# A change to a kernel

A Trainium2 kernel in raw Bass. Each change is traced through the code before it is run; then its result is given, and at the end why.

## The inputs

From the reference program:

~~~python
kernel_name = 'mk_decoder_preln_d1_seqx_r4_a886c4'
~~~

The reference program's inputs, by name, type and shape:

~~~text
x: float32 [4, 1024, 256]
ctx_1024: float32 [4, 77, 256]
L0_attn_WQ: float32 [256, 256]
L0_attn_WK: float32 [256, 256]
L0_attn_WO: float32 [256, 256]
L0_attn_Winv: float32 [256, 256]
L0_attn_U_b: float32 [256, 64]
L0_attn_V_b: float32 [256, 64]
L0_attn_W_b: float32 [256, 64]
L0_attn_bias_b: float32 [256]
L0_attn_U_t: float32 [256, 64]
L0_attn_V_t: float32 [256, 64]
L0_attn_W_t: float32 [256, 64]
L0_attn_X_t: float32 [256, 64]
L0_attn_bias_t: float32 [256]
L0_attn_alpha_bi: float32 []
L0_attn_alpha_tri: float32 []
L0_xattn_q_w: float32 [256, 256]
L0_xattn_k_w: float32 [256, 256]
L0_xattn_norm_w: float32 [256]
L0_xattn_gate_w: float32 [256, 256]
L0_xattn_gate_b: float32 [256]
L0_ffn_w_gate: float32 [704, 256]
L0_ffn_w_up: float32 [704, 256]
L0_ffn_w_down: float32 [256, 704]
~~~

## The kernel

This version passes the check below. Parts that the changes do not touch are left out, as marked.

~~~python
from contextlib import ExitStack
import concourse.bass as bass
from concourse import mybir
F32 = mybir.dt.float32
F32R = mybir.dt.float32r
BF16 = mybir.dt.bfloat16
I32 = mybir.dt.int32
ALU = mybir.AluOpType
ACT = mybir.ActivationFunctionType
AX = mybir.AxisListType
P = 128
LN_EPS = 1e-5
RMS_EPS = 1e-6
QBLOCK = 16
FP4_TOP = 6.0
SCALE_FLOOR = 1e-12
TIE_DOWN = 1.0 + 2.0 ** -22
EXPONENT_BITS = 0x7F800000
ROUNDER = 1.5 * 2.0 ** 22
MASKED = -1.0e30
START = 1
def decoder_layer(nc, x, ctx_in, WQ, WK, WO, Winv, U_b, V_b, W_b, bias_b, U_t, V_t, W_t, X_t, bias_t,
                  alpha_bi, alpha_tri, q_w, k_w, norm_w, gate_w, gate_b, w_gate, w_up, w_down, out):
    B, S, D = x.shape
    C = ctx_in.shape[1]
    R = U_b.shape[1]
    I = w_gate.shape[0]
    KD = D // P
    TPB = S // P
    NT = B * TPB
    HALF = TPB // 2
    HTOK = HALF * P
    KI = -(-I // P)
    ILAST = I - (KI - 1) * P
    CH = I // 2
    XB = D // QBLOCK
    HB = I // QBLOCK
    CTX0 = P - C
    SCALE = float(D) ** -0.5
    assert D == 2 * P and HTOK == 512 and R == 64 and CH <= 512 and C <= P and CH % QBLOCK == 0
    chunks = [[list(range(c, min(c + 4, i + 2))) for c in range(0, i + 2, 4)] for i in range(TPB)]
    chunk0 = [sum(len(c) for c in chunks[:i]) for i in range(TPB + 1)]
    CPB = chunk0[TPB]
    with ExitStack() as ctx:
        def sb(name, shape, dt=F32):
            return ctx.enter_context(nc.sbuf_tensor(name, shape, dt))
        def sem(name):
            return ctx.enter_context(nc.semaphore(name))
# ... lines 49 to 53 left out
        inv_count = sb("inv_count", [P, TPB])
# ... lines 55 to 70 left out
        gate_row = sb("gate_row", [P, D])
        ctx_rows = sb("ctx_rows", [C, B, D])
        inner = sb("inner", [P, KD, 2 * R])
        gwT = sb("gwT", [P, KD, D])
        proj_w = sb("proj_w", [P, KD, 6 * R])
        out_w1 = sb("out_w1", [P, D])
        out_w2 = sb("out_w2", [R + 1, D])
        att_w = sb("att_w", [P, KD, D])
        ctxT = sb("ctxT", [P, KD, B * C])
        ctx_keys = sb("ctx_keys", [P, KD, B * C])
        X = sb("X", [P, NT, D])
# ... lines 82 to 90 left out
        bi = sb("bi", [P, S])
        tri = sb("tri", [R + 1, S])
        st2 = sb("st2", [P, HALF, 6])
        mv2 = sb("mv2", [P, TPB, 2])
        sm = sb("sm", [P, 8, TPB])
        nrm = sb("nrm", [P, HALF, D])
        nT = sb("nT", [P, KD, S])
        tT = sb("tT", [P, KD, S])
        V = sb("V", [P, TPB, D])
        hid = sb("hid", [P, TPB, D])
        gz = sb("gz", [P, 2, D])
# ... lines 102 to 115 left out
        RAW = 2 * KI * D + KD * I
        RPB = RAW // B
        RBLK = RPB // QBLOCK
# ... lines 119 to 147 left out
        ps = ctx.enter_context(nc.psum_tensor("ps", [P, 8, 512], F32))
        flat = ps[:, :, :].rearrange("p b n -> p (b n)")
        w_in = [sem(f"w_in{k}") for k in range(6)]
# ... lines 151 to 158 left out
        s_proj, s_used, s_z, s_tri0, s_tri = (sem(n) for n in ("proj", "proj_used", "zE_ready", "tri0_ready", "tri_ready"))
        s_y, s_x1, s_st2, s_mv2, s_fac, s_fc = (sem(n) for n in ("y_ready", "x1_ready", "st2_s", "mv2_s", "factors", "factor_steps"))
        s_n, s_hid, s_v, s_base, s_t2, s_nT, s_tt, s_tT = (sem(n) for n in ("n_ready", "hid_ready", "V_ready", "base_ready", "t2", "nT_ready", "tt", "tT_ready"))
        s_g, s_gz, s_th = (sem(n) for n in ("gate_ready", "gz_ready", "th_ready"))
        s_S, s_mx, s_nb, s_exp, s_pt, s_pT, s_pv = (sem(n) for n in ("logits", "max_s", "nbias_s", "exp_done", "pt", "pT_ready", "pv"))
# ... lines 164 to 179 left out
        def rows(w):
            return w.rearrange("(j p) n -> p j n", p=P)
# ... lines 182 to 184 left out
            def load(k, *pairs):
                for dst, src in pairs:
                    sp.dma_start(dst, src, allow_slow_non_contiguous=len(src.shape) == 2 and src.shape[1] <= KD).then_inc(w_in[k], 16)
# ... lines 188 to 211 left out
        def _(pool):
# ... lines 213 to 215 left out
            def after(ins):
                ins.then_inc(s_pc, 1)
                steps[0] += 1
                pool.wait_ge(s_pc, steps[0])
# ... lines 220 to 233 left out
            def rstd_half(q, h):
                c = slice(h * HALF, (h + 1) * HALF)
                pool.wait_ge(s_mv1, q + 1)
                g.tensor_tensor(rstd1[:, c], mv[:, c, 1], powers[:, 0, 0:HALF], ALU.add).then_inc(s_ve1, 1)
                pool.wait_ge(s_ve1, q + 1)
                g.tensor_tensor(rstd1[:, c], rstd1[:, c], powers[:, 2, 0:HALF], ALU.pow).then_inc(s_rs1, 1)
            def z_half(q, h):
                pool.wait_ge(s_used, 5 * q + 4)
                if h or not isinstance(q, int) or q:
                    pool.wait_ge(s_tri, q)
                g.tensor_tensor(zE[:], scanE[:], inv_row[:, h * HTOK:(h + 1) * HTOK],
                                ALU.mult).then_inc(s_z, 1)
            def factors_half(b, h):
                q = b * 2 + h
                c = slice(h * HALF, (h + 1) * HALF)
                pool.wait_ge(s_mv2, q + 1)
                var = mv2[:, c, 1]
                seq = [
                    (sm[:, 0, c], var, powers[:, 0, 0:HALF], ALU.add),
                    (sm[:, 1, c], sm[:, 0, c], powers[:, 2, 0:HALF], ALU.pow),
                    (sm[:, 2, c], sm[:, 1, c], sm[:, 1, c], ALU.mult),
                    (sm[:, 3, c], sm[:, 2, c], var, ALU.mult),
                    (sm[:, 4, c], sm[:, 3, c], powers[:, 1, 0:HALF], ALU.add),
                    (sm[:, 5, c], sm[:, 4, c], powers[:, 2, 0:HALF], ALU.pow),
                    (sm[:, 6, c], sm[:, 4, c], powers[:, 3, 0:HALF], ALU.pow),
                    (sm[:, 7, c], sm[:, 1, c], sm[:, 5, c], ALU.mult),
                ]
                for k, (o, a, w, op) in enumerate(seq):
                    g.tensor_tensor(o, a, w, op).then_inc(s_fc, 1)
                    pool.wait_ge(s_fc, q * len(seq) + (k + 1))
                g.sem_inc(s_fac, 1)
            def values_half(b, h):
                q = b * 2 + h
                pool.wait_ge(s_n, q + 1)
                pool.wait_ge(s_pv, START + b * TPB)
                for i in range(h * HALF, (h + 1) * HALF):
                    last = g.tensor_tensor(V[:, i, :], nrm[:, i % HALF, :], norm_row[:], ALU.mult)
                last.then_inc(s_v, 1)
                pool.wait_ge(s_hid, q + 1)
                for i in range(h * HALF, (h + 1) * HALF):
                    last = g.tensor_tensor(X[:, b * TPB + i, :], X[:, b * TPB + i, :], hid[:, i, :], ALU.add)
                last.then_inc(s_base, 1)
            def wait_apart(col, sem_, value):
                pool.wait_ge(sem_, value)
                g.tensor_tensor(pool_carrier[:, col:col + 1], powers[:, 0, 0:1], powers[:, 1, 0:1], ALU.add)
            def raw_quarter(b):
                part = raw[:, bass.ds(b * RPB, RPB)] if not isinstance(b, int) else raw[:, b * RPB:(b + 1) * RPB]
                blk = part.rearrange("p (b k) -> p b k", k=QBLOCK)
                wide = lambda k: wsc[:, k, :].unsqueeze(2).broadcast_to([P, RBLK, QBLOCK])
                wait_apart(0, s_wsc, b + 1)
                g.tensor_tensor(blk, blk, wide(3), ALU.mult).then_inc(s_wy, 1)
                wait_apart(1, s_wm, b + 1)
                g.tensor_tensor(part, part, wm[:], ALU.add).then_inc(s_ws, 1)
                wait_apart(2, s_ws, b * 2 + 1)
                g.tensor_tensor(part, part, wm[:], ALU.subtract).then_inc(s_ws, 1)
                wait_apart(3, s_ws, b * 2 + 2)
                g.tensor_tensor(blk, blk, wide(1), ALU.mult).then_inc(s_wq, 1)
            def batch(b, more):
                for h in range(2):
                    factors_half(b, h)
                    if h == 0:
                        pool.wait_ge(w_in[3], 16 * 6)
                    values_half(b, h)
                if more:
                    for h in range(2):
                        rstd_half(b * 2 + (2 + h), h)
                        z_half(b * 2 + (2 + h), h)
                raw_quarter(b)
            pool.wait_ge(prep_v, 1)
            for h in range(2):
                rstd_half(h, h)
                z_half(h, h)
            with pool.Fori(0, B - 1) as b:
                batch(b, True)
            batch(B - 1, False)
            pool.wait_ge(s_mv3, NT)
            g.tensor_tensor(rstd3[:, 0, :], mv3[:, :, 1], powers[:, 0, :], ALU.add).then_inc(s_r3, 1)
            pool.wait_ge(s_r3, 1)
            g.tensor_tensor(rstd3[:, 0, :], rstd3[:, 0, :], powers[:, 2, :], ALU.pow).then_inc(s_r3, 1)
            def round_x(m):
                pool.wait_ge(s_xm, m + 1)
                g.tensor_tensor(xy, xy, xm, ALU.add).then_inc(s_xa, 1)
                pool.wait_ge(s_xa, m + 1)
                g.tensor_tensor(xy, xy, xm, ALU.subtract).then_inc(s_xr, 1)
                pool.wait_ge(s_xr, m + 1)
                if not (isinstance(m, int) and m == 0):
                    pool.wait_ge(s_t3, m)
                g.tensor_tensor(xq.rearrange("p (b k) -> p b k", k=QBLOCK), xy.rearrange("p (b k) -> p b k", k=QBLOCK),
                                xs[:, 1, :].unsqueeze(2).broadcast_to([P, XB, QBLOCK]), ALU.mult).then_inc(s_xq, 1)
            def round_h(n):
                pool.wait_ge(s_hm, n + 1)
                if not (isinstance(n, int) and n == 0):
                    pool.wait_ge(s_hq, n)
                g.tensor_tensor(ht, hy, hm, ALU.add).then_inc(s_ht, 1)
                pool.wait_ge(s_ht, n + 1)
                g.tensor_tensor(ht, ht, hm, ALU.subtract).then_inc(s_hr, 1)
            round_x(0)
# ... lines 331 to 339 left out
        def _(act):
            a = nc.scalar
            for s_ in (s_exp, s_pT, s_hqT):
                a.sem_inc(s_, START)
            def xnT_half(q, h):
                for j in range(2):
                    act.wait_ge(s_t1, q * 2 + (j + 1))
                    act.wait_ge(s_proj, q * 5)
                    a.activation(xnT[:, :, j * 2 * P:(j + 1) * 2 * P],
                                 ps[:, 6 + j, :].rearrange("p (k n) -> p k n", k=KD), ACT.Copy).then_inc(s_xnT, 1)
            def nT_pair(b, j):
                act.wait_ge(s_t2, START + b * 4 + (j + 1))
                a.activation(nT[:, :, j * 2 * P:(j + 1) * 2 * P],
                             ps[:, 4 + j % 2, :].rearrange("p (k n) -> p k n", k=KD), ACT.Copy).then_inc(s_nT, 1)
            def tT_half(b, h):
                for m in range(KD):
                    act.wait_ge(s_tt, b * 4 + (h * 2 + m + 1))
                    a.activation(tT[:, m, h * HTOK:(h + 1) * HTOK], ps[:, m, :], ACT.Copy).then_inc(s_tT, 1)
            def gate_tile(b, i):
                act.wait_ge(s_gz, b * TPB + (i + 1))
                a.activation(th[:, i, :], gz[:, i % 2, :], ACT.Tanh, scale=0.5).then_inc(s_th, 1)
            def exp_tile(b, i):
                n = b * TPB + i
                act.wait_ge(s_nb, n + 1)
                if i >= 2:
                    act.wait_ge(s_pt, b * CPB + chunk0[i - 1])
                L = (i + 2) * P
                a.activation(prob[:, i % 2, CTX0:L], flat[:, CTX0:L], ACT.Exp, bias=nbias[:, i:i + 1],
                             scale=SCALE, accum_out=rsum[:, i:i + 1]).then_inc(s_exp, 1)
            def turn_tile(b, i):
                if i >= 2:
                    act.wait_ge(s_pv, START + b * TPB + (i - 1))
                for c, blocks in enumerate(chunks[i]):
                    k = chunk0[i] + c
                    act.wait_ge(s_pt, b * CPB + (k + 1))
                    bank, m0, m = 3 + k % 2, blocks[0], len(blocks)
                    if m0 == 0:
                        a.activation(probT[0:C, i % 2, 0, :], ps[0:C, bank, 0:P], ACT.Copy)
                        last = a.activation(probT[:, i % 2, 1:m, :], ps[:, bank, P:m * P], ACT.Copy)
                    else:
                        last = a.activation(probT[:, i % 2, m0:m0 + m, :], ps[:, bank, 0:m * P], ACT.Copy)
                    last.then_inc(s_pT, 1)
            def batch(b, more):
                nT_pair(b, 0)
                nT_pair(b, 1)
                tT_half(b, 0)
                for i in range(HALF):
                    gate_tile(b, i)
                nT_pair(b, 2)
                nT_pair(b, 3)
                tT_half(b, 1)
                for i in range(HALF, TPB):
                    gate_tile(b, i)
                for i in range(TPB + 1):
                    if i < TPB:
                        exp_tile(b, i)
                    if i:
                        turn_tile(b, i - 1)
                    if more and i in (0, 2):
                        xnT_half(b * 2 + (2 + i // 2), i // 2)
            act.wait_ge(prep_mm, 2)
            a.activation(woT, ps[:, 1, :].rearrange("p (j n) -> p j n", j=KD), ACT.Copy).then_inc(prep_ev, 1)
            act.wait_ge(prep_mm, 3)
            a.activation(gwT[:], ps[:, 2, :].rearrange("p (j n) -> p j n", j=KD), ACT.Copy).then_inc(prep_ev, 1)
            act.wait_ge(prep_mm, 6)
            a.activation(ctxT[:, 0, :], ps[:, 5, 0:B * C], ACT.Copy)
            a.activation(ctxT[:, 1, :], ps[:, 6, 0:B * C], ACT.Copy).then_inc(prep_ev, 1)
            act.wait_ge(prep_mm, 7)
            for m in range(KD):
# ... lines 409 to 411 left out
            a.activation(out_w1[:], ps[:, 2, 0:D], ACT.Copy)
            a.activation(out_w2[:], ps[0:R + 1, 3, 0:D], ACT.Copy).then_inc(prep_ev, 1)
            act.wait_ge(prep_mm, 9)
            for m in range(KD):
# ... lines 416 to 432 left out
            def norm3(m, u):
                act.wait_ge(s_neg, 1)
                if m not in (0, 1) if isinstance(m, int) else True:
                    act.wait_ge(s_xy, m - 1)
                at = (lambda k: rstd3[:, k, m:m + 1]) if isinstance(m, int) else (lambda k: rstd3[:, k, bass.ds(m, 1)])
                a.activation(xh[u], X[:, m, :], ACT.Identity, bias=at(1), scale=at(0)).then_inc(s_xh, 1)
            def x_high(m, u):
                act.wait_ge(s_t3, m + 1)
                a.activation(xq_h[:, u, :, :], ps[:, 4, 0:KD * P].rearrange("p (k n) -> p k n", k=KD),
                             ACT.Copy).then_inc(s_xqT, 1)
            def down_turn(n):
                act.wait_ge(s_th2, n + 1)
                act.wait_ge(s_dn, START + n)
                a.activation(hqT[:, 0:4, :], ps[:, 5, :].rearrange("p (k n) -> p k n", n=P), ACT.Copy)
                a.activation(hqT[:, 4, :], ps[:, 6, 0:P], ACT.Copy)
                a.activation(hqT[0:ILAST, 5, :], ps[0:ILAST, 6, P:2 * P], ACT.Copy).then_inc(s_hqT, 1)
            def silu(n, c, first=False):
                act.wait_ge(s_gu, n * 2 + (c + 1))
                if not first:
                    act.wait_ge(s_h, n * 2 - (1 - c))
                a.activation(sg[:, c * CH:(c + 1) * CH], ps[:, c, 0:CH], ACT.Silu).then_inc(s_sg, 1)
# ... lines 454 to 478 left out
        def _(pe):
# ... lines 480 to 534 left out
            last.then_inc(prep_mm, 1)
            def t1_half(q, h):
                pe.wait_ge(s_xn, q + 1)
                pe.wait_ge(s_used, q * 5)
                for j in range(2):
                    for k in range(KD):
                        for t in range(2):
                            last = turn(ps[:, 6 + j, (k * 2 + t) * P:(k * 2 + t + 1) * P],
                                        xn[:, j * 2 + t, k * P:(k + 1) * P], ident[:])
                    last.then_inc(s_t1, 1)
            def proj_half(q, h):
                tiles = [(P, lambda k: proj_w[:, k, 0:2 * R]), (P, lambda k: proj_w[:, k, 2 * R:4 * R]),
                         (R, lambda k: proj_w[:, k, 4 * R:5 * R]), (R, lambda k: xt[:, k, :]),
                         (R, lambda k: proj_w[:, k, 5 * R:6 * R])]
                pe.wait_ge(s_xnT, q * 2 + 2)
                for t, (m, w_) in enumerate(tiles):
                    if t >= 2:
                        pe.wait_ge(s_used, q * 5 + (t - 1))
                    for k in range(KD):
                        last = mm(ps[0:m, 6 + t % 2, :], w_(k), xnT[:, k, :], start=(k == 0), stop=(k == KD - 1))
                    last.then_inc(s_proj, 1)
            def y_tile(b, i):
                if i == 0:
                    pe.wait_ge(s_tri, b * 2 + 2)
                    pe.wait_ge(s_exp, START + b * TPB)
                    pe.wait_ge(s_pT, START + b * CPB)
                if i >= 4:
                    pe.wait_ge(s_x1, b * TPB + (i - 3))
                c = slice(i * P, (i + 1) * P)
                mm(ps[:, i % 4, 0:D], bi[:, c], out_w1[:], start=True, stop=False)
                mm(ps[:, i % 4, 0:D], tri[:, c], out_w2[:], start=False, stop=True).then_inc(s_y, 1)
            def t2_pair(b, j):
                pe.wait_ge(s_n, b * 2 + (j // 2 + 1))
                if j == 1:
                    pe.wait_ge(s_d, START + b * TPB)
                if j >= 2:
                    pe.wait_ge(s_nT, b * 4 + (j - 1))
                for k in range(KD):
                    for t in range(2):
                        last = turn(ps[:, 4 + j % 2, (k * 2 + t) * P:(k * 2 + t + 1) * P],
                                    nrm[:, (j * 2 + t) % HALF, k * P:(k + 1) * P], ident[:])
                last.then_inc(s_t2, 1)
            def tt_half(b, h):
                pe.wait_ge(s_nT, b * 4 + (h * 2 + 2))
                if h == 0:
                    pe.wait_ge(s_x1, b * TPB + 6)
                else:
                    pe.wait_ge(s_tT, b * 4 + 2)
                for m in range(KD):
                    for k in range(KD):
                        last = mm(ps[:, m, :], att_w[:, k, m * P:(m + 1) * P], nT[:, k, h * HTOK:(h + 1) * HTOK],
                                  start=(k == 0), stop=(k == KD - 1))
                    last.then_inc(s_tt, 1)
            def gate_tile(b, i):
                if i < 2:
                    pe.wait_ge(s_x1, b * TPB + TPB)
                else:
                    pe.wait_ge(s_gz, b * TPB + (i - 1))
                for k in range(KD):
                    last = mm(ps[:, 2 + i % 2, 0:D], nT[:, k, i * P:(i + 1) * P], gwT[:, k, :],
                              start=(k == 0), stop=(k == KD - 1))
                last.then_inc(s_g, 1)
            def logits_tile(b, i):
                if i == 0:
                    pe.wait_ge(s_tT, b * 4 + 4)
                    pe.wait_ge(s_gz, b * TPB + TPB)
                else:
                    pe.wait_ge(s_exp, START + b * TPB + i)
                q = slice(i * P, (i + 1) * P)
                L = (i + 2) * P
                for k in range(KD):
                    mm(flat[:, CTX0:P], nT[:, k, q], ctx_keys[:, k, bass.ds(b * C, C)] if not isinstance(b, int) else
                       ctx_keys[:, k, b * C:(b + 1) * C], start=(k == 0), stop=(k == KD - 1))
                for lo in range(P, L, 512) if False else [v for v in (P, 512, 1024) if v < L]:
                    hi = min(L, (lo // 512 + 1) * 512)
                    diag = hi == L
                    for k in range(KD):
                        last = mm(flat[:, lo:hi], tT[:, k, q], nT[:, k, lo - P:hi - P], start=(k == 0),
                                  stop=(k == KD - 1 and not diag), skip_group_check=diag)
                    if diag:
                        last = mm(flat[:, L - P:L], ident16[:], causal[:], start=False, stop=True,
                                  skip_group_check=True)
                last.then_inc(s_S, 1)
            def turn_tile(b, i):
                pe.wait_ge(s_exp, START + b * TPB + (i + 1))
                for c, blocks in enumerate(chunks[i]):
                    k = chunk0[i] + c
                    if k >= 2:
                        pe.wait_ge(s_pT, START + b * CPB + (k - 1))
                    for s_, m in enumerate(blocks):
                        if m == 0:
                            last = turn(ps[0:C, 3 + k % 2, 0:P], prob[:, i % 2, CTX0:P], ident[:])
                        else:
                            last = turn(ps[:, 3 + k % 2, s_ * P:(s_ + 1) * P], prob[:, i % 2, m * P:(m + 1) * P], ident[:])
                    last.then_inc(s_pt, 1)
            def pv_tile(b, i):
                if i:
                    pe.wait_ge(s_d, START + b * TPB + i)
                else:
                    pe.wait_ge(s_nT, b * 4 + 4)
                    pe.wait_ge(s_v, START + b * 2 + 2)
                pe.wait_ge(s_pT, START + b * CPB + chunk0[i + 1])
                crow = ctx_rows[:, b, :]
                mm(ps[:, 5, 0:D], probT[0:C, i % 2, 0, :], crow, start=True, stop=False)
                for m in range(1, i + 2):
                    last = mm(ps[:, 5, 0:D], probT[:, i % 2, m, :], V[:, m - 1, :], start=False, stop=(m == i + 1))
                last.then_inc(s_pv, 1)
            def batch(b, more):
                for i in range(HALF):
                    y_tile(b, i)
                t2_pair(b, 0)
                t2_pair(b, 1)
                for i in range(HALF, TPB):
                    y_tile(b, i)
                tt_half(b, 0)
                for i in range(HALF):
                    gate_tile(b, i)
                t2_pair(b, 2)
                t2_pair(b, 3)
                tt_half(b, 1)
                for i in range(HALF, TPB):
                    gate_tile(b, i)
                for i in range(TPB + 1):
                    if i < TPB:
                        logits_tile(b, i)
                    if more and i < 4:
                        (t1_half if i % 2 == 0 else proj_half)(b * 2 + (2 + i // 2), i // 2)
                    if i:
                        turn_tile(b, i - 1)
                        pv_tile(b, i - 1)
            pe.wait_ge(prep_ev, 6)
            for h in range(2):
                t1_half(h, h)
                proj_half(h, h)
            with pe.Fori(0, B - 1) as b:
                batch(b, True)
            batch(B - 1, False)
            for t in range(2 * KD):
# ... lines 673 to 699 left out
            def x_turn(m, first=False):
                pe.wait_ge(s_xq, m + 1)
                if not first:
                    pe.wait_ge(s_lo, m)
                for k in range(KD):
                    last = turn(ps[:, 4, k * P:(k + 1) * P], xq[:, k * P:(k + 1) * P], ident[:])
                last.then_inc(s_t3, 1)
# ... lines 707 to 718 left out
            def h_turn(n, first=False):
                pe.wait_ge(s_hq, n + 1)
                if not first:
                    pe.wait_ge(s_hqT, START + n)
                for k in range(KI):
                    cols = P if k < KI - 1 else ILAST
                    last = turn(ps[0:cols, 5 + k // 4, (k % 4) * P:(k % 4 + 1) * P], hq[:, k * P:k * P + cols], ident[:])
                last.then_inc(s_th2, 1)
            def down(n):
                pe.wait_ge(s_hqT, START + n + 1)
                pe.wait_ge(s_y3, START + n)
                for k in range(KI):
                    rows_ = P if k < KI - 1 else ILAST
                    last = mm(ps[:, 7, 0:D], hqT[0:rows_, k, :], wdT[0:rows_, k, :], start=(k == 0), stop=(k == KI - 1))
                last.then_inc(s_dn, 1)
# ... lines 734 to 758 left out
        def _(ve):
# ... lines 760 to 789 left out
            def wait_apart(sem_, value):
                ve.wait_ge(sem_, value)
                v.memset(carrier[:, carried[0]:carried[0] + 1], 0.0)
                carried[0] += 1
            def norm1_half(b, q, h):
                wait_apart(x_in, b * 16 + 16)
                c0 = h * HALF
                for i in range(c0, c0 + HALF):
                    last = v.bn_stats(st[:, i, :], X[:, b * TPB + i, :])
                last.then_inc(s_st1, 1)
                wait_apart(s_st1, q + 1)
                for i in range(c0, c0 + HALF):
                    last = v.bn_aggr(mv[:, i, :], st[:, i, :])
                last.then_inc(s_mv1, 1)
            def xn_half(b, q, h):
                ve.wait_ge(s_rs1, q + 1)
                ve.wait_ge(s_t1, q * 2)
                for i in range(h * HALF, (h + 1) * HALF):
                    last = v.tensor_scalar(xn[:, i % HALF, :], X[:, b * TPB + i, :], mv[:, i, 0:1], rstd1[:, i:i + 1],
                                           ALU.subtract, ALU.mult)
                last.then_inc(s_xn, 1)
            def sums_half(b, q, h):
                c = slice(h * HTOK, (h + 1) * HTOK)
                def scan(o, part, bank, k):
                    ve.wait_ge(s_proj, q * 5 + k)
                    start = o[:, HTOK - 1:HTOK] if h else 0.0
                    v.tensor_tensor_scan(o[:, :], ones[part, :].broadcast_to([part.stop, HTOK]), ps[part, bank, :], start, ALU.mult,
                                         ALU.add).then_inc(s_used, 1)
                scan(scanA[:, :], slice(0, P), 6, 1)
                ve.wait_ge(s_proj, q * 5 + 2)
                ve.wait_ge(s_used, q * 5 + 1)
                ve.wait_ge(s_y, b * TPB)
                v.tensor_tensor(bi[:, c], scanA[:], ps[:, 7, :], ALU.mult).then_inc(s_used, 1)
                scan(scanD[:, :], slice(0, R), 6, 3)
                if h or not isinstance(q, int) or q:
                    ve.wait_ge(s_z, q)
                scan(scanE[:, :], slice(0, R), 7, 4)
                ve.wait_ge(s_proj, q * 5 + 5)
                v.tensor_tensor(tri0, scanD[:], ps[0:R, 6, :], ALU.mult).then_inc(s_used, 1)
                ve.wait_ge(s_used, q * 5 + 5)
                ve.wait_ge(s_z, q + 1)
                v.tensor_tensor(tri[0:R, c], tri0, zE[:], ALU.mult).then_inc(s_tri, 1)
            def x1_half(b, h):
                q = b * 2 + h
                for i in range(h * HALF, (h + 1) * HALF):
                    n = b * TPB + i
                    ve.wait_ge(s_y, n + 1)
                    v.scalar_tensor_tensor(X[:, n, :], ps[:, i % 4, 0:D], inv_count[:, i:i + 1], X[:, n, :],
                                           ALU.mult, ALU.add).then_inc(s_x1, 1)
                    if i > h * HALF:
                        wait_apart(s_x1, n)
                        v.bn_stats(st2[:, i % HALF - 1, :], X[:, n - 1, :])
                wait_apart(s_x1, b * TPB + (h + 1) * HALF)
                v.bn_stats(st2[:, HALF - 1, :], X[:, b * TPB + ((h + 1) * HALF - 1), :]).then_inc(s_st2, 1)
                wait_apart(s_st2, q + 1)
                for i in range(h * HALF, (h + 1) * HALF):
                    last = v.bn_aggr(mv2[:, i, :], st2[:, i % HALF, :])
                last.then_inc(s_mv2, 1)
            def norm2_half(b, h):
                q = b * 2 + h
                ve.wait_ge(s_fac, q + 1)
                ve.wait_ge(s_t2, START + q * 2)
                ve.wait_ge(s_v, START + q)
                for i in range(h * HALF, (h + 1) * HALF):
                    last = v.tensor_scalar(nrm[:, i % HALF, :], X[:, b * TPB + i, :], mv2[:, i, 0:1], sm[:, 7, i:i + 1],
                                           ALU.subtract, ALU.mult)
                last.then_inc(s_n, 1)
                for i in range(h * HALF, (h + 1) * HALF):
                    last = v.tensor_scalar(hid[:, i, :], X[:, b * TPB + i, :], mv2[:, i, 0:1], sm[:, 1, i:i + 1],
                                           ALU.subtract, ALU.mult)
                last.then_inc(s_hid, 1)
            def gate_tile(b, i):
                ve.wait_ge(s_g, b * TPB + (i + 1))
                if i >= 2:
                    ve.wait_ge(s_th, b * TPB + (i - 1))
                v.scalar_tensor_tensor(gz[:, i % 2, :], ps[:, 2 + i % 2, 0:D], sm[:, 6, i:i + 1], gate_row[:],
                                       ALU.mult, ALU.add).then_inc(s_gz, 1)
            def max_tile(b, i):
                n = b * TPB + i
                ve.wait_ge(s_S, n + 1)
                v.tensor_reduce(mx[:, i:i + 1], flat[:, CTX0:(i + 2) * P], AX.X, ALU.max).then_inc(s_mx, 1)
                ve.wait_ge(s_mx, n + 1)
                v.tensor_scalar(nbias[:, i:i + 1], mx[:, i:i + 1], -SCALE, None, ALU.mult).then_inc(s_nb, 1)
            def mix_tile(b, i):
                n = b * TPB + i
                ve.wait_ge(s_exp, START + n + 1)
                v.reciprocal(rinv[:, i:i + 1], rsum[:, i:i + 1]).then_inc(s_ri, 1)
                ve.wait_ge(s_ri, n + 1)
                ve.wait_ge(s_pv, START + n + 1)
                v.scalar_tensor_tensor(dmix[:, 0, :], ps[:, 5, 0:D], rinv[:, i:i + 1], hid[:, i, :], ALU.mult,
                                       ALU.subtract).then_inc(s_d, 1)
                ve.wait_ge(s_d, START + n + 1)
                ve.wait_ge(s_th, n + 1)
                v.scalar_tensor_tensor(dmix[:, 1, :], th[:, i, :], 1.0, dmix[:, 0, :], ALU.add,
                                       ALU.mult).then_inc(s_e, 1)
                ve.wait_ge(s_e, n + 1)
                ve.wait_ge(s_base, b * 2 + (i // HALF + 1))
                v.scalar_tensor_tensor(X[:, n, :], dmix[:, 1, :], 0.5, X[:, n, :], ALU.mult, ALU.add).then_inc(s_x2, 1)
                wait_apart(s_x2, n + 1)
                v.bn_stats(st3[:], X[:, n, :]).then_inc(s_st3, 1)
                wait_apart(s_st3, n + 1)
                v.bn_aggr(mv3_tile[:], st3[:]).then_inc(s_ag3, 1)
                ve.wait_ge(s_ag3, n + 1)
                v.tensor_copy(mv3[:, n, :], mv3_tile[:]).then_inc(s_mv3, 1)
            def raw_scales(b):
                part = raw[:, bass.ds(b * RPB, RPB)] if not isinstance(b, int) else raw[:, b * RPB:(b + 1) * RPB]
                ve.wait_ge(w_in[5], 16 * 5)
                v.tensor_reduce(wsc[:, 0, :], part.rearrange("p (b k) -> p b k", k=QBLOCK), AX.X, ALU.max,
                                apply_absolute_value=True).then_inc(s_wchain, 1)
                ve.wait_ge(s_wchain, b * 3 + 1)
                v.tensor_scalar(wsc[:, 1, :], wsc[:, 0, :], 1.0 / FP4_TOP, SCALE_FLOOR, ALU.mult, ALU.max)
                v.tensor_scalar(wsc[:, 2, :], wsc[:, 0, :], TIE_DOWN / FP4_TOP, SCALE_FLOOR, ALU.mult,
                                ALU.max).then_inc(s_wchain, 1)
                ve.wait_ge(s_wchain, b * 3 + 2)
                v.reciprocal(wsc[:, 3, :], wsc[:, 2, :]).then_inc(s_wsc, 1)
            def raw_rounder(b):
                part = raw[:, bass.ds(b * RPB, RPB)] if not isinstance(b, int) else raw[:, b * RPB:(b + 1) * RPB]
                ve.wait_ge(s_wy, b + 1)
                v.tensor_scalar(wm[:].bitcast(I32), part.bitcast(I32), EXPONENT_BITS, None,
                                ALU.bitwise_and).then_inc(s_wchain, 1)
                ve.wait_ge(s_wchain, b * 3 + 3)
                v.tensor_scalar(wm[:], wm[:], 1.0, ROUNDER, ALU.max, ALU.mult).then_inc(s_wm, 1)
            def batch(b, more):
                x1_half(b, 0)
                norm2_half(b, 0)
                x1_half(b, 1)
                for i in range(HALF):
                    gate_tile(b, i)
                norm2_half(b, 1)
                for i in range(HALF, TPB):
                    gate_tile(b, i)
                for i in range(TPB + 1):
                    if i < TPB:
                        max_tile(b, i)
                    if more and i < 4:
                        q, h = b * 2 + (2 + i // 2), i // 2
                        if i % 2 == 0:
                            norm1_half(b + 1, q, h)
                            xn_half(b + 1, q, h)
                        else:
                            sums_half(b + 1, q, h)
                    if i:
                        mix_tile(b, i - 1)
                    if i == 4:
                        raw_scales(b)
                    if i == 6:
                        raw_rounder(b)
            for h in range(2):
                norm1_half(0, h, h)
                xn_half(0, h, h)
                sums_half(0, h, h)
            with ve.Fori(0, B - 1) as b:
                batch(b, True)
            batch(B - 1, False)
            ve.wait_ge(s_r3, 2)
# ... lines 945 to 954 left out
            XSTEPS, HSTEPS = 4, 4
            def x_max(m, u):
                ve.wait_ge(s_xh, m + 1)
                v.tensor_reduce(xs[:, 0, :], blk(xh[u]), AX.X, ALU.max, apply_absolute_value=True).then_inc(s_xc, 1)
            def x_scales(m):
                ve.wait_ge(s_xc, m * XSTEPS + 1)
                if not (isinstance(m, int) and m == 0):
                    ve.wait_ge(s_xq, m)
                v.tensor_scalar(xs[:, 1, :], xs[:, 0, :], 1.0 / FP4_TOP, SCALE_FLOOR, ALU.mult, ALU.max)
                v.tensor_scalar(xs[:, 2, :], xs[:, 0, :], TIE_DOWN / FP4_TOP, SCALE_FLOOR, ALU.mult, ALU.max).then_inc(s_xc, 1)
            def x_inverse(m):
                ve.wait_ge(s_xc, m * XSTEPS + 2)
                v.reciprocal(xs[:, 3, :], xs[:, 2, :]).then_inc(s_xc, 1)
            def x_scaled(m, u):
                ve.wait_ge(s_xc, m * XSTEPS + 3)
                v.tensor_tensor(blk(xy), blk(xh[u]), wide(xs[:, 3, :], XB), ALU.mult).then_inc(s_xy, 1)
            def x_exponent(m):
                ve.wait_ge(s_xy, m + 1)
                v.tensor_scalar(xm.bitcast(I32), xy.bitcast(I32), EXPONENT_BITS, None, ALU.bitwise_and).then_inc(s_xc, 1)
            def x_rounder(m):
                ve.wait_ge(s_xc, m * XSTEPS + 4)
                v.tensor_scalar(xm, xm, 1.0, ROUNDER, ALU.max, ALU.mult).then_inc(s_xm, 1)
            def x_low(m, u):
                ve.wait_ge(s_xqT, m + 1)
                v.tensor_tensor(xq_l[:, u, :, :], ps[:, 4, 0:KD * P].rearrange("p (k n) -> p k n", k=KD),
                                xq_h[:, u, :, :].bitcast(F32), ALU.subtract).then_inc(s_lo, 1)
            def h_chunk(n, c):
                ve.wait_ge(s_sg, n * 2 + (c + 1))
                v.tensor_tensor(hh[:, c * CH:(c + 1) * CH], sg[:, c * CH:(c + 1) * CH], ps[:, 2 + c, 0:CH],
                                ALU.mult).then_inc(s_h, 1)
            def h_max(n):
                ve.wait_ge(s_h, n * 2 + 2)
                v.tensor_reduce(hs[:, 0, :], blk(hh), AX.X, ALU.max, apply_absolute_value=True).then_inc(s_hc, 1)
            def h_scales(n, row):
                ve.wait_ge(s_hc, n * HSTEPS + 1)
                v.tensor_scalar(hs[:, row, :], hs[:, 0, :], 1.0 / FP4_TOP, SCALE_FLOOR, ALU.mult, ALU.max)
                v.tensor_scalar(hs[:, 2, :], hs[:, 0, :], TIE_DOWN / FP4_TOP, SCALE_FLOOR, ALU.mult, ALU.max).then_inc(s_hc, 1)
            def h_inverse(n):
                ve.wait_ge(s_hc, n * HSTEPS + 2)
                v.reciprocal(hs[:, 3, :], hs[:, 2, :]).then_inc(s_hc, 1)
            def h_scaled(n, first):
                ve.wait_ge(s_hc, n * HSTEPS + 3)
                if not first:
                    ve.wait_ge(s_ht, n)
                v.tensor_tensor(blk(hy), blk(hh), wide(hs[:, 3, :], HB), ALU.mult).then_inc(s_hy, 1)
            def h_exponent(n, first):
                ve.wait_ge(s_hy, n + 1)
                if not first:
                    ve.wait_ge(s_hr, n)
                v.tensor_scalar(hm.bitcast(I32), hy.bitcast(I32), EXPONENT_BITS, None, ALU.bitwise_and).then_inc(s_hc, 1)
            def h_rounder(n):
                ve.wait_ge(s_hc, n * HSTEPS + 4)
                v.tensor_scalar(hm, hm, 1.0, ROUNDER, ALU.max, ALU.mult).then_inc(s_hm, 1)
            def h_rescaled(n, row, first=False):
                ve.wait_ge(s_hr, n + 1)
                if not first:
                    ve.wait_ge(s_th2, n)
                v.tensor_tensor(blk(hq), blk(ht), wide(hs[:, row, :], HB), ALU.mult).then_inc(s_hq, 1)
            def last_sum(n):
                ve.wait_ge(s_dn, START + n + 1)
                v.tensor_tensor(X[:, n, :], ps[:, 7, 0:D], X[:, n, :], ALU.add).then_inc(s_y3, 1)
# ... lines 1016 to 1061 left out
_INS = ['x', 'ctx_1024', 'L0_attn_WQ', 'L0_attn_WK', 'L0_attn_WO', 'L0_attn_Winv', 'L0_attn_U_b', 'L0_attn_V_b',
# ... lines 1063 to 1065 left out
def kernel(**inputs):
# ... lines 1067 to 1072 left out
    for name in _INS:
# ... lines 1074 to 1077 left out
        args.append(nc.dram_tensor(f"in_{name}_dram", a.shape, _mybir.dt.from_np(a.dtype), kind="ExternalInput").ap())
    shape = tuple(inputs["x"].shape)
    args.append(nc.dram_tensor("out_0_dram", shape, _mybir.dt.float32, kind="ExternalOutput").ap())
# ... lines 1081 to 1084 left out
~~~

## The check

Each version is built for the chip and then run in the instruction-level simulator with its race detector on. The run must end, and the outputs must be finite and agree with the reference within bounds. A version can fail by a data race, a semaphore race, a deadlock, NaN or inf, wrong values, a read of memory that it has not written, or a refusal by the build. The simulator fills memory that was never written with NaN and refuses most reads of bytes that still belong to an earlier tile.

## Change 1, to the kernel above

~~~diff
--- before.py
+++ after.py
@@ -41,6 +41,7 @@
     chunks = [[list(range(c, min(c + 4, i + 2))) for c in range(0, i + 2, 4)] for i in range(TPB)]
     chunk0 = [sum(len(c) for c in chunks[:i]) for i in range(TPB + 1)]
     CPB = chunk0[TPB]
+    GATES = [[0, 1], [], [2, 3], [4, 5], [], [6, 7], [], [], []]
     with ExitStack() as ctx:
         def sb(name, shape, dt=F32):
             return ctx.enter_context(nc.sbuf_tensor(name, shape, dt))
@@ -289,20 +290,24 @@
                 wait_apart(3, s_ws, b * 2 + 2)
                 g.tensor_tensor(blk, blk, wide(1), ALU.mult).then_inc(s_wq, 1)
             def batch(b, more):
-                for h in range(2):
-                    factors_half(b, h)
-                    if h == 0:
-                        pool.wait_ge(w_in[3], 16 * 6)
-                    values_half(b, h)
+                factors_half(b, 1)
+                values_half(b, 1)
                 if more:
-                    for h in range(2):
-                        rstd_half(b * 2 + (2 + h), h)
-                        z_half(b * 2 + (2 + h), h)
+                    rstd_half(b * 2 + 2, 0)
+                    z_half(b * 2 + 2, 0)
+                    rstd_half(b * 2 + 3, 1)
                 raw_quarter(b)
+                if more:
+                    z_half(b * 2 + 3, 1)
+                    factors_half(b + 1, 0)
+                    values_half(b + 1, 0)
             pool.wait_ge(prep_v, 1)
             for h in range(2):
                 rstd_half(h, h)
                 z_half(h, h)
+            factors_half(0, 0)
+            pool.wait_ge(w_in[3], 16 * 6)
+            values_half(0, 0)
             with pool.Fori(0, B - 1) as b:
                 batch(b, True)
             batch(B - 1, False)
@@ -350,11 +355,11 @@
             def nT_pair(b, j):
                 act.wait_ge(s_t2, START + b * 4 + (j + 1))
                 a.activation(nT[:, :, j * 2 * P:(j + 1) * 2 * P],
-                             ps[:, 4 + j % 2, :].rearrange("p (k n) -> p k n", k=KD), ACT.Copy).then_inc(s_nT, 1)
+                             ps[:, 4 + j, :].rearrange("p (k n) -> p k n", k=KD), ACT.Copy).then_inc(s_nT, 1)
             def tT_half(b, h):
                 for m in range(KD):
                     act.wait_ge(s_tt, b * 4 + (h * 2 + m + 1))
-                    a.activation(tT[:, m, h * HTOK:(h + 1) * HTOK], ps[:, m, :], ACT.Copy).then_inc(s_tT, 1)
+                    a.activation(tT[:, m, h * HTOK:(h + 1) * HTOK], ps[:, 6 * h + m, :], ACT.Copy).then_inc(s_tT, 1)
             def gate_tile(b, i):
                 act.wait_ge(s_gz, b * TPB + (i + 1))
                 a.activation(th[:, i, :], gz[:, i % 2, :], ACT.Tanh, scale=0.5).then_inc(s_th, 1)
@@ -383,20 +388,20 @@
                 nT_pair(b, 0)
                 nT_pair(b, 1)
                 tT_half(b, 0)
-                for i in range(HALF):
-                    gate_tile(b, i)
-                nT_pair(b, 2)
-                nT_pair(b, 3)
-                tT_half(b, 1)
-                for i in range(HALF, TPB):
-                    gate_tile(b, i)
                 for i in range(TPB + 1):
                     if i < TPB:
                         exp_tile(b, i)
+                    if i == 1:
+                        nT_pair(b, 2)
+                        nT_pair(b, 3)
+                    if i == 2:
+                        tT_half(b, 1)
+                    if more and i in (3, 5):
+                        xnT_half(b * 2 + (2 + (i - 3) // 2), (i - 3) // 2)
                     if i:
                         turn_tile(b, i - 1)
-                    if more and i in (0, 2):
-                        xnT_half(b * 2 + (2 + i // 2), i // 2)
+                    for t in GATES[i]:
+                        gate_tile(b, t)
             act.wait_ge(prep_mm, 2)
             a.activation(woT, ps[:, 1, :].rearrange("p (j n) -> p j n", j=KD), ACT.Copy).then_inc(prep_ev, 1)
             act.wait_ge(prep_mm, 3)
@@ -535,7 +540,10 @@
             last.then_inc(prep_mm, 1)
             def t1_half(q, h):
                 pe.wait_ge(s_xn, q + 1)
-                pe.wait_ge(s_used, q * 5)
+                if h:
+                    pe.wait_ge(s_used, q * 5)
+                elif not isinstance(q, int):
+                    pe.wait_ge(s_tT, q * 2)
                 for j in range(2):
                     for k in range(KD):
                         for t in range(2):
@@ -553,59 +561,59 @@
                     for k in range(KD):
                         last = mm(ps[0:m, 6 + t % 2, :], w_(k), xnT[:, k, :], start=(k == 0), stop=(k == KD - 1))
                     last.then_inc(s_proj, 1)
-            def y_tile(b, i):
-                if i == 0:
-                    pe.wait_ge(s_tri, b * 2 + 2)
-                    pe.wait_ge(s_exp, START + b * TPB)
-                    pe.wait_ge(s_pT, START + b * CPB)
-                if i >= 4:
-                    pe.wait_ge(s_x1, b * TPB + (i - 3))
-                c = slice(i * P, (i + 1) * P)
-                mm(ps[:, i % 4, 0:D], bi[:, c], out_w1[:], start=True, stop=False)
-                mm(ps[:, i % 4, 0:D], tri[:, c], out_w2[:], start=False, stop=True).then_inc(s_y, 1)
+            def y_half(b, h):
+                pe.wait_ge(s_tri, b * 2 + (h + 1))
+                if h == 0:
+                    pe.wait_ge(s_used, b * 10 + 10)
+                else:
+                    pe.wait_ge(s_x1, b * TPB + HALF)
+                for i in range(h * HALF, (h + 1) * HALF):
+                    c = slice(i * P, (i + 1) * P)
+                    o = ps[:, 6 + i % HALF // 2, (i % 2) * D:(i % 2 + 1) * D]
+                    mm(o, bi[:, c], out_w1[:], start=True, stop=False)
+                    mm(o, tri[:, c], out_w2[:], start=False, stop=True).then_inc(s_y, 1)
             def t2_pair(b, j):
                 pe.wait_ge(s_n, b * 2 + (j // 2 + 1))
+                if j == 0:
+                    pe.wait_ge(s_pT, START + b * CPB)
                 if j == 1:
                     pe.wait_ge(s_d, START + b * TPB)
-                if j >= 2:
-                    pe.wait_ge(s_nT, b * 4 + (j - 1))
                 for k in range(KD):
                     for t in range(2):
-                        last = turn(ps[:, 4 + j % 2, (k * 2 + t) * P:(k * 2 + t + 1) * P],
+                        last = turn(ps[:, 4 + j, (k * 2 + t) * P:(k * 2 + t + 1) * P],
                                     nrm[:, (j * 2 + t) % HALF, k * P:(k + 1) * P], ident[:])
                 last.then_inc(s_t2, 1)
             def tt_half(b, h):
                 pe.wait_ge(s_nT, b * 4 + (h * 2 + 2))
                 if h == 0:
-                    pe.wait_ge(s_x1, b * TPB + 6)
-                else:
-                    pe.wait_ge(s_tT, b * 4 + 2)
+                    pe.wait_ge(s_exp, START + b * TPB)
                 for m in range(KD):
                     for k in range(KD):
-                        last = mm(ps[:, m, :], att_w[:, k, m * P:(m + 1) * P], nT[:, k, h * HTOK:(h + 1) * HTOK],
+                        last = mm(ps[:, 6 * h + m, :], att_w[:, k, m * P:(m + 1) * P], nT[:, k, h * HTOK:(h + 1) * HTOK],
                                   start=(k == 0), stop=(k == KD - 1))
                     last.then_inc(s_tt, 1)
             def gate_tile(b, i):
-                if i < 2:
-                    pe.wait_ge(s_x1, b * TPB + TPB)
-                else:
-                    pe.wait_ge(s_gz, b * TPB + (i - 1))
+                if i >= 2 and i % 2 == 0:
+                    pe.wait_ge(s_gz, b * TPB + i)
                 for k in range(KD):
-                    last = mm(ps[:, 2 + i % 2, 0:D], nT[:, k, i * P:(i + 1) * P], gwT[:, k, :],
+                    last = mm(ps[:, 2, (i % 2) * D:(i % 2 + 1) * D], nT[:, k, i * P:(i + 1) * P], gwT[:, k, :],
                               start=(k == 0), stop=(k == KD - 1))
                 last.then_inc(s_g, 1)
             def logits_tile(b, i):
                 if i == 0:
-                    pe.wait_ge(s_tT, b * 4 + 4)
-                    pe.wait_ge(s_gz, b * TPB + TPB)
+                    pe.wait_ge(s_tT, b * 4 + 2)
                 else:
                     pe.wait_ge(s_exp, START + b * TPB + i)
+                if i == HALF:
+                    pe.wait_ge(s_tT, b * 4 + 4)
+                if i == TPB - 1:
+                    pe.wait_ge(s_gz, b * TPB + TPB)
                 q = slice(i * P, (i + 1) * P)
                 L = (i + 2) * P
                 for k in range(KD):
                     mm(flat[:, CTX0:P], nT[:, k, q], ctx_keys[:, k, bass.ds(b * C, C)] if not isinstance(b, int) else
                        ctx_keys[:, k, b * C:(b + 1) * C], start=(k == 0), stop=(k == KD - 1))
-                for lo in range(P, L, 512) if False else [v for v in (P, 512, 1024) if v < L]:
+                for lo in [v for v in (P, 512, 1024) if v < L]:
                     hi = min(L, (lo // 512 + 1) * 512)
                     diag = hi == L
                     for k in range(KD):
@@ -630,9 +638,8 @@
             def pv_tile(b, i):
                 if i:
                     pe.wait_ge(s_d, START + b * TPB + i)
-                else:
-                    pe.wait_ge(s_nT, b * 4 + 4)
-                    pe.wait_ge(s_v, START + b * 2 + 2)
+                if i % HALF == 0:
+                    pe.wait_ge(s_v, START + b * 2 + (i // HALF + 1))
                 pe.wait_ge(s_pT, START + b * CPB + chunk0[i + 1])
                 crow = ctx_rows[:, b, :]
                 mm(ps[:, 5, 0:D], probT[0:C, i % 2, 0, :], crow, start=True, stop=False)
@@ -640,25 +647,26 @@
                     last = mm(ps[:, 5, 0:D], probT[:, i % 2, m, :], V[:, m - 1, :], start=False, stop=(m == i + 1))
                 last.then_inc(s_pv, 1)
             def batch(b, more):
-                for i in range(HALF):
-                    y_tile(b, i)
                 t2_pair(b, 0)
                 t2_pair(b, 1)
-                for i in range(HALF, TPB):
-                    y_tile(b, i)
+                y_half(b, 1)
                 tt_half(b, 0)
-                for i in range(HALF):
-                    gate_tile(b, i)
-                t2_pair(b, 2)
-                t2_pair(b, 3)
-                tt_half(b, 1)
-                for i in range(HALF, TPB):
-                    gate_tile(b, i)
                 for i in range(TPB + 1):
                     if i < TPB:
                         logits_tile(b, i)
-                    if more and i < 4:
-                        (t1_half if i % 2 == 0 else proj_half)(b * 2 + (2 + i // 2), i // 2)
+                    if i == 1:
+                        t2_pair(b, 2)
+                        t2_pair(b, 3)
+                    if i == 2:
+                        tt_half(b, 1)
+                    if more and i in (3, 5):
+                        t1_half(b * 2 + (2 + (i - 3) // 2), (i - 3) // 2)
+                    if more and i in (4, 6):
+                        proj_half(b * 2 + (2 + (i - 4) // 2), (i - 4) // 2)
+                    if more and i == 7:
+                        y_half(b + 1, 0)
+                    for t in GATES[i]:
+                        gate_tile(b, t)
                     if i:
                         turn_tile(b, i - 1)
                         pv_tile(b, i - 1)
@@ -666,6 +674,7 @@
             for h in range(2):
                 t1_half(h, h)
                 proj_half(h, h)
+            y_half(0, 0)
             with pe.Fori(0, B - 1) as b:
                 batch(b, True)
             batch(B - 1, False)
@@ -826,6 +835,8 @@
                 scan(scanE[:, :], slice(0, R), 7, 4)
                 ve.wait_ge(s_proj, q * 5 + 5)
                 v.tensor_tensor(tri0, scanD[:], ps[0:R, 6, :], ALU.mult).then_inc(s_used, 1)
+            def tri_half(q, h):
+                c = slice(h * HTOK, (h + 1) * HTOK)
                 ve.wait_ge(s_used, q * 5 + 5)
                 ve.wait_ge(s_z, q + 1)
                 v.tensor_tensor(tri[0:R, c], tri0, zE[:], ALU.mult).then_inc(s_tri, 1)
@@ -833,8 +844,8 @@
                 q = b * 2 + h
                 for i in range(h * HALF, (h + 1) * HALF):
                     n = b * TPB + i
-                    ve.wait_ge(s_y, n + 1)
-                    v.scalar_tensor_tensor(X[:, n, :], ps[:, i % 4, 0:D], inv_count[:, i:i + 1], X[:, n, :],
+                    ve.wait_ge(s_y, b * TPB + (i // 2 * 2 + 2))
+                    v.scalar_tensor_tensor(X[:, n, :], ps[:, 6 + i % HALF // 2, (i % 2) * D:(i % 2 + 1) * D], inv_count[:, i:i + 1], X[:, n, :],
                                            ALU.mult, ALU.add).then_inc(s_x1, 1)
                     if i > h * HALF:
                         wait_apart(s_x1, n)
@@ -859,10 +870,10 @@
                                            ALU.subtract, ALU.mult)
                 last.then_inc(s_hid, 1)
             def gate_tile(b, i):
-                ve.wait_ge(s_g, b * TPB + (i + 1))
+                ve.wait_ge(s_g, b * TPB + (i // 2 * 2 + 2))
                 if i >= 2:
                     ve.wait_ge(s_th, b * TPB + (i - 1))
-                v.scalar_tensor_tensor(gz[:, i % 2, :], ps[:, 2 + i % 2, 0:D], sm[:, 6, i:i + 1], gate_row[:],
+                v.scalar_tensor_tensor(gz[:, i % 2, :], ps[:, 2, (i % 2) * D:(i % 2 + 1) * D], sm[:, 6, i:i + 1], gate_row[:],
                                        ALU.mult, ALU.add).then_inc(s_gz, 1)
             def max_tile(b, i):
                 n = b * TPB + i
@@ -910,34 +921,44 @@
                 ve.wait_ge(s_wchain, b * 3 + 3)
                 v.tensor_scalar(wm[:], wm[:], 1.0, ROUNDER, ALU.max, ALU.mult).then_inc(s_wm, 1)
             def batch(b, more):
-                x1_half(b, 0)
-                norm2_half(b, 0)
                 x1_half(b, 1)
-                for i in range(HALF):
-                    gate_tile(b, i)
-                norm2_half(b, 1)
-                for i in range(HALF, TPB):
-                    gate_tile(b, i)
                 for i in range(TPB + 1):
                     if i < TPB:
                         max_tile(b, i)
-                    if more and i < 4:
-                        q, h = b * 2 + (2 + i // 2), i // 2
-                        if i % 2 == 0:
-                            norm1_half(b + 1, q, h)
-                            xn_half(b + 1, q, h)
-                        else:
-                            sums_half(b + 1, q, h)
+                    if i == 1:
+                        norm2_half(b, 1)
+                    if more and i == 1:
+                        norm1_half(b + 1, b * 2 + 2, 0)
+                    if more and i == 2:
+                        xn_half(b + 1, b * 2 + 2, 0)
+                    if more and i in (4, 6):
+                        sums_half(b + 1, b * 2 + (2 + (i - 4) // 2), (i - 4) // 2)
+                    if more and i == 4:
+                        tri_half(b * 2 + 2, 0)
+                        norm1_half(b + 1, b * 2 + 3, 1)
+                    for t in GATES[i]:
+                        gate_tile(b, t)
+                    if i == 4:
+                        raw_scales(b)
                     if i:
                         mix_tile(b, i - 1)
-                    if i == 4:
-                        raw_scales(b)
-                    if i == 6:
+                    if more and i == 4:
+                        xn_half(b + 1, b * 2 + 3, 1)
+                    if i == 5:
                         raw_rounder(b)
+                    if more and i == 6:
+                        tri_half(b * 2 + 3, 1)
+                    if more and i == 7:
+                        x1_half(b + 1, 0)
+                if more:
+                    norm2_half(b + 1, 0)
             for h in range(2):
                 norm1_half(0, h, h)
                 xn_half(0, h, h)
                 sums_half(0, h, h)
+                tri_half(h, h)
+            x1_half(0, 0)
+            norm2_half(0, 0)
             with ve.Fori(0, B - 1) as b:
                 batch(b, True)
             batch(B - 1, False)
~~~

### Trace

1. The hunks, in order.
- `GATES`: gate tiles run in pairs at loop steps i = 0, 2, 3, 5.
- Pool `batch`: the first-half factors and values move to the prologue or to the end of the previous batch. `raw_quarter` now precedes `z_half(2b+3, 1)`.
- ACT: `nT_pair` reads bank 4+j, `tT_half` reads bank 6h+m, and the second-half calls and the gate tiles move into the i loop.
- PE `t1_half`: beside `s_xn`, h=0 waits on `s_tT` or on nothing. `y_half` writes banks 6 and 7. `t2_pair` writes bank 4+j and loses the `s_nT` wait. `tt_half` writes bank 6h+m. Gates go to halves of bank 2. The waits of `logits_tile` and `pv_tile` change. `batch` is reordered and `y_half(0, 0)` joins the prologue.
- DVE: `tri_half` is split off, `x1_half` reads banks 6 and 7, `gate_tile` reads bank 2, `batch` is reordered.

Numbers: TPB = 8, HALF = 4, D = 256, START = 1. `chunk0` = 0, 1, 2, 3, 5, 7, 9, 11, 14, so CPB = 14.

2. Seeds. ACT seeds `s_exp`, `s_pT` and `s_hqT`. The seeding of `s_t2`, `s_v`, `s_pv` and `s_d` is in lines left out; the printed waits are written as START plus a count.

3. Prologue. `y_half(0, 0)` waits `s_tri` ≥ 1 and `s_used` ≥ 10. The value 10 is the last read of bank 6 in `sums_half(0, 1, 1)`, and DVE's reads of bank 7 come before it. `x1_half(0, 0)` waits `s_y` ≥ 2 for tiles 0 and 1 (bank 6) and ≥ 4 for tiles 2 and 3 (bank 7), so each bank is complete before it is read. The second `start=True` in a bank comes after the first group has stopped. The Trainium skill, page "PSUM — Partial Sum Buffer", states that this clears bits, not data. `y_half(b, 1)` waits `s_x1` ≥ 8b+4, the last read of bank 7. For h=1 it also needs `tri_half(1, 1)`, and `s_tri` ≥ 2 gives that.

4. Are `t2_pair(b, 2)` and `t2_pair(b, 3)` safe in banks 6 and 7 without the `s_nT` wait? The earlier readers are `x1_half(b, 1)`. The pair waits `s_n` ≥ 2b+2, raised by `norm2_half(b, 1)`. That waits on `s_fac`, behind `s_mv2`, behind `wait_apart(s_x1, 8b+8)`. `tt_half(b, 1)` waits `s_nT` ≥ 4b+4, the ACT copies of both banks. `t1_half(q, 0)` with q = 2b+2 in the loop waits `s_tT` ≥ 4b+4. With `more` true, q is a loop expression, so that wait is emitted. Banks 6 and 7 are handed over in order.

5. Does `pv_tile(b, 0)` overwrite bank 5 before `nT_pair(b, 1)` has read it? PE has already passed `s_nT` ≥ 4b+2 in `tt_half(b, 0)`. The same wait covers bank 4 for `turn_tile`. On `V`: tile 3 reads `V[:, 0..3]`; tile 4 waits `s_v` ≥ START+2b+2.

6. Bank 2. Gates 0 and 1 follow `tt_half(b, 0)`'s wait `s_exp` ≥ START+8b, so the previous tile-7 logits have been read. Gates 2, 4 and 6 wait `s_gz` ≥ 8b+i. Tile 6 has L = 1024 and stays in banks 0 and 1. Tile 7 has L = 1152, reaches bank 2, and waits `s_gz` ≥ 8b+8. Gate 4 at i=3 reads the second half of `nT`, after `s_nT` ≥ 4b+4 at i=2. DVE gate 4 reads `sm[:, 6, 4]` after `s_fac` ≥ 2b+2 at i=1.

7. Is there a cycle at steps 0 to 2, with b = 0? PE i=0 issues logits 0 and gates 0 and 1, with no wait on gates. DVE runs max 0 and gates 0 and 1; ACT runs exp 0 and tanh 0 and 1. At i=1, PE issues logits 1, then `t2_pair(0, 2)` waits `s_n` ≥ 2. DVE's `norm2_half(0, 1)` needs `s_fac` ≥ 2, `s_t2` ≥ 3 and `s_v` ≥ 2, all raised by then. Pool's `values_half(0, 1)` needs `s_pv` ≥ 1, the seed. `mix_tile(0, 0)` needs `s_base` ≥ 1 from the prologue. At i=2, `xn_half` waits `s_rs1` ≥ 3, which Pool raises after `s_mv1` ≥ 3 from i=1. Gates 2 and 3 need tanh 0 and 1, done at i=0. Nothing stalls.

8. Steps 3 to 5. PE gate 4 at i=3 waits `s_gz` ≥ 4, from DVE i=2. DVE i=3 waits `s_th` ≥ 3 and ≥ 4, from ACT i=2. At i=4 `sums_half(1, 2, 0)` waits `s_z` ≥ 2, and Pool's `z_half(2, 0)` waits `s_used` ≥ 14, `s_tri` ≥ 2; it then releases `tri_half(2, 0)`. `norm1_half` raises `s_mv1` to 4, Pool's `rstd_half(3, 1)` follows, and Pool enters `raw_quarter`. `raw_scales` at i=4 gives `s_wsc`, Pool gives `s_wy`, `raw_rounder` at i=5 gives `s_wm`. Pool reaches `z_half(3, 1)` before DVE i=6 needs `s_z` ≥ 4. Gates 6 and 7 at i=5 need tanh 4 and 5, from ACT i=3.

9. ACT at i=3 runs `xnT_half` before `turn_tile(2)`. It needs `s_t1` ≥ 5 and 6 from PE's `t1_half` at i=3, which needs only `s_xn` ≥ 3 and `s_tT` ≥ 4. At i=5, `t1_half(3, 1)` needs `s_xn` ≥ 4, from DVE i=4 after `mix_tile(3)`; `pv_tile(3)` is issued at PE i=4. At i=4 `proj_half` precedes `pv_tile(3)` on PE, and `sums_half` precedes `mix_tile(3)` on DVE, so the two orders agree.

10. Step 7 to 8. PE i=7 issues logits 7, then `y_half(1, 0)` with `s_used` ≥ 20 from DVE i=6, then turn 6 and pv 6. DVE i=7 runs mix 6 and then `x1_half(1, 0)`. `bi` and `tri` are overwritten at i=4 after `s_y` ≥ 8(b+1), raised by `y_half(b, 1)` early. Pool's `factors_half(1, 0)` overwrites `sm[:, :, 0:4]`, last read by DVE gate 3, well before `s_mv2` ≥ 3. `values_half(1, 0)` waits `s_pv` ≥ 9, pv 7.

11. Do rewritten SBUF buffers have a chain? `norm2_half(1, 0)` writes `nrm` after `s_t2` ≥ 5 and `s_v` ≥ 3, and writes `hid[0:4]` after mixes 0 to 3 on the same engine, each followed by own-semaphore waits. ACT's `nT_pair(1, 0)` overwrites `nT`, read by logits 7; ACT waited `s_nb` for tile 7. ACT's `th[:, 0]` is rewritten after `s_gz`, which DVE raises after mix 7. `rstd1[:, 0:4]` is rewritten after `s_mv1`, later than its DVE readers. `mv2[:, 4:8]` is rewritten in `x1_half(1, 1)`; Pool's reads ended at `s_fac` ≥ 2.

12. Bank 3: `turn_tile(b, 0)` has k=0 and no `s_pT` wait, but `t2_pair(b, 0)` waited `s_pT` ≥ START+14b. Bank 0 in `tt_half(b, 0)` follows exp 7, which follows max 7. `logits_tile(b, 0)` waits `s_tT` ≥ 4b+2. `prob[:, 0]` at exp 0 is behind `s_nb`, hence logits 0, hence `s_pT`. The last batch drops only the `more` work; every semaphore total matches the earlier version.

13. No cycle and no unordered access was found in the printed lines. The riskiest new access is `t2_pair(b, 2)` into bank 6, closed by `pe.wait_ge(s_n, b * 2 + (j // 2 + 1))`. The forecast is a pass; the residual risk is a race against lines left out.

Verdict before the run: it passes the check (chance of passing: 66 in 100).

### Result

The version passed the check.

## Why change 1 passed

A near version failed with a data race:

~~~text
PsumBankConflict: PSUM bank conflict (core 0): DVE READ(ps) and the earlier PE WRITE(ps) both use PSUM bank 6, partitions 0-31, and nothing orders them: the earlier instruction is PE instruction #100 and engine DVE is only synchronized with PE instructions through #98.
Prior Instruction I-1179 :  PE Matmult out=[dt.float32@ps_set+3328:[[4096, 128], [1, 256]]] in=[dt.float32@out_w2_set:[[256, 65], [1, 256]], dt.float32@tri_set+128:[[1024, 65], [1, 128]]] start_tensor_calc=False stop_tensor_calc=True tile_size=(128, 128) tile_position=(0, 0)  update:S[y_ready]++1
[cut]
~~~

From that version to this one:

~~~diff
--- before.py
+++ after.py
@@ -42,5 +42,5 @@
     chunk0 = [sum(len(c) for c in chunks[:i]) for i in range(TPB + 1)]
     CPB = chunk0[TPB]
-    GATES = [[0], [1], [2], [3], [4, 5], [6, 7], [], [], []]
+    GATES = [[0, 1], [], [2, 3], [4, 5], [], [6, 7], [], [], []]
     with ExitStack() as ctx:
         def sb(name, shape, dt=F32):
@@ -594,6 +594,6 @@
                     last.then_inc(s_tt, 1)
             def gate_tile(b, i):
-                if i >= 2:
-                    pe.wait_ge(s_gz, b * TPB + (i - 1))
+                if i >= 2 and i % 2 == 0:
+                    pe.wait_ge(s_gz, b * TPB + i)
                 for k in range(KD):
                     last = mm(ps[:, 2, (i % 2) * D:(i % 2 + 1) * D], nT[:, k, i * P:(i + 1) * P], gwT[:, k, :],
@@ -845,5 +845,5 @@
                 for i in range(h * HALF, (h + 1) * HALF):
                     n = b * TPB + i
-                    ve.wait_ge(s_y, n + 1)
+                    ve.wait_ge(s_y, b * TPB + (i // 2 * 2 + 2))
                     v.scalar_tensor_tensor(X[:, n, :], ps[:, 6 + i % HALF // 2, (i % 2) * D:(i % 2 + 1) * D], inv_count[:, i:i + 1], X[:, n, :],
                                            ALU.mult, ALU.add).then_inc(s_x1, 1)
@@ -871,5 +871,5 @@
                 last.then_inc(s_hid, 1)
             def gate_tile(b, i):
-                ve.wait_ge(s_g, b * TPB + (i + 1))
+                ve.wait_ge(s_g, b * TPB + (i // 2 * 2 + 2))
                 if i >= 2:
                     ve.wait_ge(s_th, b * TPB + (i - 1))
~~~

Banks 6 and 7 now hold two output tiles each: `ps[:, 6 + i % HALF // 2, (i % 2) * D:(i % 2 + 1) * D]`. Tiles 0 and 1 share bank 6 in disjoint columns. The rule comes from the Trainium skill, page "PSUM — Partial Sum Buffer": two engines must be kept apart by bank and quadrant, not by address, and disjoint columns still collide. The message applies the same rule.

The near version waited `ve.wait_ge(s_y, n + 1)` in `x1_half`. For tile 0 that is 1, raised by tile 0's last matmul. The prior instruction I-1179 writes `ps_set+3328`, which is 6 × 512 + 256, from `tri_set+128`: tile 1's closing matmul. DVE was synchronized through #98, and tile 1's two matmuls end at #100. The DVE read is tile 0's `scalar_tensor_tensor`: tile 1's read waits for `s_y` ≥ 2, which that matmul raises, and the reads of `sums_half` lie before `y_half`'s wait on `s_used`. The kernel before the change had the same wait and was safe because `ps[:, i % 4, 0:D]` gave each tile in flight its own bank.

This version waits `b * TPB + (i // 2 * 2 + 2)`: 2 for tiles 0 and 1, 4 for tiles 2 and 3. Each bank is fully written before DVE reads it. `y_half` keeps PE out afterwards with `s_x1` ≥ `b * TPB + HALF`. The run shows the simulator only.

On a chip. No chip run of this version is shown, and a pass in the simulator leaves that open.

The trace in hindsight. Step 3 decided it: `s_y` ≥ 2 for bank 6 and ≥ 4 for bank 7, each bank complete before it is read. Step 13 ranked `t2_pair(b, 2)` as the riskiest access, but the near version broke at the wait of step 3. Step 2 rested on left-out lines for the seeds of `s_t2`, `s_v`, `s_pv` and `s_d`, and steps 7, 10 and 11 used them. The pass settles those seeds and the doubt of step 13 about left-out lines, for the simulator.

To carry over. When a change packs two matmul outputs into one PSUM bank, check that the reader's wait value covers the last matmul into that bank, not only the one that wrote its own columns, and that the next write waits for the last read of the bank.
